# A change to a kernel

A Trainium2 kernel in raw Bass. Each change is traced through the code before it is run; then its result is given, and at the end why.

## The inputs

From the reference program:

~~~python
kernel_name = 'mk_xattn_ffn_d2_seqx_r4_0e161b'
~~~

The reference program's inputs, by name, type and shape:

~~~text
x: float32 [16, 128, 256]
ctx_1024: float32 [16, 128, 256]
mask_Bx1x1xS2_ik0: int32 [16, 1, 1, 128]
L0_xattn_Wq: float32 [256, 256]
L0_xattn_bq: float32 [256]
L0_xattn_Wk: float32 [256, 256]
L0_xattn_bk: float32 [256]
L0_xattn_Wv: float32 [256, 256]
L0_xattn_bv: float32 [256]
L0_xattn_gamma: float32 [256]
L0_xattn_beta: float32 [256]
L0_ffn_Wr: float32 [8, 256]
L0_ffn_br: float32 [8]
L0_ffn_Wl1: float32 [8, 256, 1024]
L0_ffn_bl1: float32 [8, 1024]
L0_ffn_Wl2: float32 [8, 512, 256]
L0_ffn_bl2: float32 [8, 256]
L0_ffn_biases_N: float32 [8]
L1_xattn_Wq: float32 [256, 1024]
L1_xattn_Wk: float32 [256, 1024]
L1_xattn_Wv: float32 [256, 1024]
L1_xattn_Wk_ip: float32 [256, 1024]
L1_xattn_Wv_ip: float32 [256, 1024]
L1_xattn_Wk_ap: float32 [256, 1024]
L1_xattn_Wv_ap: float32 [256, 1024]
L1_xattn_Wo: float32 [1024, 256]
L1_xattn_bo: float32 [256]
L1_xattn_rel_k: float32 [33, 64]
L1_xattn_rel_v: float32 [33, 64]
L1_xattn_alpha: float32 []
L1_xattn_beta: float32 []
L1_ffn_w1: float32 [1024, 256]
L1_ffn_conv_w: float32 [1024, 1, 3]
L1_ffn_conv_b: float32 [1024]
L1_ffn_w2: float32 [256, 1024]
~~~

## The kernel

This version passes the check below. Parts that the changes do not touch are left out, as marked.

~~~python
from contextlib import ExitStack
import numpy as np
import concourse.bass as bass
from concourse import mybir
F32 = mybir.dt.float32
BF16 = mybir.dt.bfloat16
I32 = mybir.dt.int32
U32 = mybir.dt.uint32
ALU = mybir.AluOpType
ACT = mybir.ActivationFunctionType
X = mybir.AxisListType.X
P = 128
NB = 16
D = 256
KD = D // P
NH = 16
DH0 = D // NH
STRIP = 32
HPT = P // STRIP
MT0 = NH // HPT
# ... lines 21 to 23 left out
EPS = 1e-5
TEXT, IMG = 77, 16
MAXREL = 16
NE = 8
TOPK = 2
HE = 512
KH = HE // P
ROWS_E = NB * P + P
N_TILES = (NB * P * TOPK + NE * (P - 1)) // P
class Link:
    def __init__(self, eng, sem, per):
        self.eng, self.sem, self.per, self.n, self.base = eng, sem, per, 0, 0
    def begin(self, b):
        self.base, self.n = b * self.per, 0
    def add(self, ins):
        ins.then_inc(self.sem, 1)
        self.n += 1
        assert self.n <= self.per, self.n
        return self.base + self.n
    def wait(self, count):
        apart(self.eng, self.sem, count)
# ... lines 45 to 48 left out
def since(eng, sem, count):
    if isinstance(count, int) and count <= 0:
        return
    eng.wait_ge(sem, count)
def apart(eng, sem, count):
    if not isinstance(count, int):
        count = eng.to_reg(count)
        eng.wait_ge(sem, 1)
    since(eng, sem, count)
# ... lines 58 to 82 left out
def layer0(nc, t, shared):
    with ExitStack() as ctx:
        early, used = shared["early"], [0]
        def sb(name, shape, dt=F32):
            n = int(np.prod(shape[1:]))
            if dt != F32 or used[0] + n > early.shape[1]:
                return ctx.enter_context(nc.sbuf_tensor(name, shape, dt))
            a = early[:, used[0]:used[0] + n]
            used[0] += n
            if len(shape) == 3:
                a = a.rearrange("p (a b) -> p a b", a=shape[1])
            if len(shape) == 4:
                a = a.rearrange("p (a b c) -> p a b c", a=shape[1], b=shape[2])
            return a
        def ps(name, shape, dt=F32):
            return ctx.enter_context(nc.psum_tensor(name, shape, dt))
        def sem(name):
            shared["semaphores"].append(nc.alloc_semaphore(name=name))
            return shared["semaphores"][-1]
# ... lines 102 to 105 left out
        ident, before, ones = cst("ident"), cst("before"), cst("ones")
        wq = sb("a_wq", [P, KD, MT0 * P])
        wk = sb("a_wk", [P, KD, MT0 * P])
        wv = sb("a_wv", [P, KD, D])
        wr = sb("a_wr", [P, KD, NE])
        bq = sb("a_bq", [P, MT0])
        bqs = sb("a_bqs", [P, MT0])
        bk = sb("a_bk", [P, MT0])
        bv = sb("a_bv", [P, D])
        gamma = sb("a_gamma", [P, D])
# ... lines 116 to 122 left out
        x_res = [sb(f"a_xr{p}", [P, D]) for p in range(2)]
        c_res = [sb(f"a_cr{p}", [P, D]) for p in range(2)]
        keep = [sb(f"a_keep{p}", [P, P]) for p in range(2)]
        stat = sb("a_stat", [P, 3, 6])
        agg = sb("a_agg", [P, 3, 2])
        rstd = sb("a_rstd", [P, 3, 2])
        xn = [sb(f"a_xn{p}", [P, D]) for p in range(2)]
# ... lines 130 to 143 stand in the diff
        score = sb("a_score", [P, NE])
        biased = sb("a_biased", [P, NE])
        best = sb("a_best", [P, 8])
        best_at = sb("a_best_at", [P, 8], U32)
# ... lines 148 to 171 left out
        S = [ps(f"a_S{j}", [P, MT0, P]) for j in range(HPT)]
        M = [ps(f"a_M{j}", [P, 512]) for j in range(2)]
        T = [ps(f"a_T{j}", [P, 512]) for j in range(2)]
        s_w = sem("a_weights")
        s_setup = sem("a_setup")
        s_bqs = sem("a_bqs")
# ... lines 178 to 184 stand in the diff
        s_pad = sem("a_pad")
        s_count = sem("a_count")
        l_norm, l_max, l_out, l_choose, l_list, l_fin = (sem("al_" + n) for n in "norm max out choose list final".split())
        l_norm2 = sem("al_norm2")
        l_pool = [sem(f"al_pool{k}") for k in range(3)]
        W = [(wq[:, :, :], t["L0_wqT"].rearrange("(k p) n -> p k n", p=P)),
# ... lines 191 to 194 left out
             (bv[:, :], t["L0_bv"].partition_broadcast(P)),
             (gamma[:, :], t["L0_gamma"].partition_broadcast(P)),
             (beta[:, :], t["L0_beta"].partition_broadcast(P)),
             (br[:, :], t["L0_br"].partition_broadcast(P)),
             (pick_bias[:, :], t["L0_pick_bias"].partition_broadcast(P)),
             (const[:, :], t["const"])]
        W_READY = 16 * len(W)
        def by_batch(steps):
            def run(eng):
                for b in range(4):
                    steps(b, b // 2, b % 2)
                with eng.Fori(2, NB // 2 - 2) as i:
# ... lines 207 to 211 left out
        def there(b):
            return not isinstance(b, int) or 0 <= b < NB
# ... lines 214 to 217 left out
        def _(sp):
            def store(b, p):
                sp.wait_ge(g["x1"], b + 1)
                sp.dma_start(rows_of(t["x1"], b), x1[p][:, :]).then_inc(s_x1out[p], 16)
# ... lines 222 to 229 left out
            def load_residual(b, p):
                since(sp, g["x1"], b - 1)
                sp.dma_start(x_res[p][:, :], rows_of(t["x"], b)).then_inc(s_res[p], 16)
# ... lines 233 to 249 left out
            for e in range(NE):
                n = sp.value_load(count_i[0:1, e:e + 1], min_val=0, max_val=NB * P)
                sp.dma_start(t["lists"][bass.ds(n + e * ROWS_E, P)], zeros[:, :]).then_inc(s_pad, 16)
# ... lines 253 to 256 left out
        def _(pool):
            nc.gpsimd.memset(zeros[:, :], 0.0).then_inc(s_setup, 1)
            nc.gpsimd.memset(shared["mhalf"][:, :], -0.5).then_inc(s_setup, 1)
            for p in range(2):
                nc.gpsimd.memset(va[p][:, :, :], 1.0).then_inc(s_setup, 1)
            pool.wait_ge(s_setup, 4)
            def inverse_std(link, eps, ready, done, b, k):
                apart(pool, ready, b + 1)
                link.begin(b)
                link(nc.gpsimd.tensor_scalar(rstd[:, k, 0:1], agg[:, k, 1:2], eps, None, ALU.add))
                nc.gpsimd.tensor_tensor(rstd[:, k, 1:2], rstd[:, k, 0:1], shared["mhalf"][:, :], ALU.pow).then_inc(done, 1)
            links = [Link(pool, l, 1) for l in l_pool]
            def std(n, b):
                eps, var, done = ((EPS, "var", "rstd"), (EPS0, "var1", "rstd1"), (EPS, "var2", "rstd2"))[n]
                inverse_std(links[n], eps, g[var], g[done], b, n)
            def residual(b, i, p):
                pool.wait_ge(s_res[p], 32 * (i + 1))
                nc.gpsimd.tensor_tensor(c_res[p][:, :], c_res[p][:, :], bv[:, :], ALU.add)
                nc.gpsimd.tensor_tensor(x_res[p][:, :], x_res[p][:, :], beta[:, :], ALU.add).then_inc(g["res"], 1)
            def scatter(b, p):
                apart(pool, g["slot"], b + 1)
                for k in range(TOPK):
                    nc.gpsimd.indirect_dma_start(t["lists"], bass.IndirectOffsetOnAxis(slot_i[p][:, k:k + 1], 0),
                                                 xn1[p][:, :], None).then_inc(s_sc[p], 16)
            for b in range(3):
                std(0, b)
# ... lines 283 to 292 stand in the diff
                    residual(b + 1, i + p, 1 - p)
                if there(b - 2):
                    scatter(b - 2, p)
# ... lines 296 to 299 left out
        def _(act):
# ... lines 301 to 304 left out
            nc.scalar.activation(bqs[:, :], bq[:, :], ACT.Copy, scale=SCALE0).then_inc(s_bqs, 1)
            act.wait_ge(s_bqs, 1)
            act.wait_ge(s_setup, 4)
            def project(b, p):
                act.wait_ge(g["t_mm"], b + 1)
                since(act, g["v_mm"], b - 1)
                nc.scalar.activation(tT[p][:, :, :], T[0][:, :].rearrange("p (c n) -> p c n", c=4), ACT.Copy).then_inc(g["t_sb"], 1)
            def queries(b, p):
                act.wait_ge(g["q_mm"], b + 1)
                since(act, g["s_mm"], b)
                for m in range(MT0):
                    ins = nc.scalar.activation(qT[:, m, :], M[0][:, m * P:(m + 1) * P], ACT.Identity,
                                               bias=bqs[:, m:m + 1], scale=SCALE0)
                ins.then_inc(g["q_sb"], 1)
            def values(b, p):
                act.wait_ge(g["v_mm"], b + 1)
                since(act, g["pv_mm"], 4 * (b - 1))
                nc.scalar.activation(va[p][:, :, 0:DH0], M[0][:, 0:D].rearrange("p (h d) -> p h d", h=NH), ACT.Copy)\
                    .then_inc(g["v_sb"], 1)
            def exps(b, p, h):
                act.wait_ge(g["s_sub"], 2 * b + h + 1)
                nc.scalar.activation(soft[p][h][:, :, :, :], soft[p][h][:, :, :, :], ACT.Exp).then_inc(g["s_exp"], 1)
            def probs(b, k):
                act.wait_ge(g["p_mm"], 4 * b + k + 1)
# ... lines 329 to 334 stand in the diff
                nc.scalar.activation(xn1T[:, :, :], T[1][:, 0:D].rearrange("p (c n) -> p c n", c=KD), ACT.Copy).then_inc(g["t1_sb"], 1)
            def exp_scores(b):
                act.wait_ge(g["score"], b + 1)
# ... lines 338 to 340 left out
            queries(0, 0)
            values(0, 0)
            project(1, 1)
# ... lines 344 to 349 stand in the diff
                    exp_scores(b - 2)
                if there(b + 1):
                    values(b + 1, 1 - p)
                if there(b + 2):
                    project(b + 2, p)
                if there(b):
                    for k in range(HPT):
                        probs(b, k)
                if there(b - 1):
                    next_rows(b - 1)
                if there(b + 1):
# ... lines 361 to 364 left out
        def _(pe):
            pe.wait_ge(s_w, W_READY)
            def transposes(b, i, p):
# ... lines 368 to 374 stand in the diff
                    ins = nc.tensor.transpose(T[0][:, (KD + c) * P:(KD + c + 1) * P], c_in[p][:, c * P:(c + 1) * P], ident)
                ins.then_inc(g["t_mm"], 1)
            def strips(out, w, src, done):
                for m in range(MT0):
# ... lines 379 to 382 left out
            def queries(b, p):
                pe.wait_ge(g["t_sb"], b + 1)
                since(pe, g["v_sb"], b)
# ... lines 386 to 392 stand in the diff
                for c in range(KD):
                    ins = nc.tensor.matmul(M[0][:, 0:D], tT[p][:, KD + c, :], wv[:, c, :], start=(c == 0), stop=(c == KD - 1))
                ins.then_inc(g["v_mm"], 1)
            def scores(b, p):
                pe.wait_ge(g["q_sb"], b + 1)
                pe.wait_ge(g["k_sb"], b + 1)
                since(pe, g["s_sub"], 2 * b)
                for m in range(MT0):
                    for j in range(HPT):
                        r = slice(j * STRIP, (j + 1) * STRIP)
                        ins = nc.tensor.matmul(S[j][:, m, :], qT[r, m, :], kT[r, m, :], start=True, stop=True)
                ins.then_inc(g["s_mm"], 1)
            def probabilities(b, p, k):
                pe.wait_ge(g["s_exp"], 2 * b + k // 2 + 1)
# ... lines 407 to 412 stand in the diff
                    pe.wait_ge(g["v_sb"], b + 2)
                for m in range(MT0):
                    ins = nc.tensor.transpose(bank[:, m * P:(m + 1) * P], soft[p][k // 2][:, k % 2, m, :], ident)
                ins.then_inc(g["p_mm"], 1)
            def attend(b, p, k):
# ... lines 418 to 431 stand in the diff
                for c in range(KD):
                    ins = nc.tensor.transpose(T[1][:, c * P:(c + 1) * P], xn1[p][:, c * P:(c + 1) * P], ident)
                ins.then_inc(g["t1_mm"], 1)
            def router(b):
                pe.wait_ge(g["t1_sb"], b + 1)
                for c in range(KD):
                    ins = nc.tensor.matmul(T[1][:, D:D + NE], xn1T[:, c, :], wr[:, c, :], start=(c == 0), stop=(c == KD - 1))
                ins.then_inc(g["r_mm"], 1)
            def places(b):
                pe.wait_ge(g["chosen"], b + 1)
                nc.tensor.matmul(T[1][:, D + NE:D + 2 * NE], before, chosen[:, :], start=True, stop=True)
                nc.tensor.matmul(T[1][:, D + 2 * NE:D + 3 * NE], ones, chosen[:, :], start=True, stop=True)\
# ... lines 444 to 447 left out
            values(0, 0)
            transposes(1, 0, 1)
            scores(0, 0)
# ... lines 451 to 456 stand in the diff
                    transposes(b + 2, i + 1, p)
                if there(b + 1):
                    scores(b + 1, 1 - p)
                if there(b - 2):
                    places(b - 2)
                if there(b):
                    probabilities(b, p, 0)
                for k in range(HPT):
                    if k + 1 < HPT and there(b):
                        probabilities(b, p, k + 1)
                    if k == HPT - 1 and there(b - 1):
                        next_rows(b - 1, 1 - p)
                    if there(b):
                        attend(b, p, k)
                if there(b - 1):
# ... lines 472 to 474 left out
        def _(dve):
# ... lines 476 to 481 left out
            onehot, slots, weights = shared["onehot"], shared["slots"], shared["weights"]
# ... lines 483 to 488 left out
            def keep_mask(b, p):
                since(dve, g["k_sb"], b - 1)
                nc.vector.tensor_scalar(keep[p][:, :], mask_in[p][:, :], 0.0, cst("aug"), ALU.not_equal, ALU.not_equal)\
                    .then_inc(g["keep"], 1)
            def norm_var(done):
                norm.wait(done)
                nc.vector.bn_aggr(agg[:, 0, :], stat[:, 0, :]).then_inc(g["var"], 1)
            def norm_rows(b, p):
                dve.wait_ge(g["rstd"], b + 1)
                since(dve, g["t_mm"], b - 1)
                nc.vector.tensor_scalar(xn[p][:, :], x_in[p][:, :], agg[:, 0, 0:1], rstd[:, 0, 1:2], ALU.subtract, ALU.mult)\
                    .then_inc(g["xn"], 1)
# ... lines 501 to 504 left out
            def keys(b, p):
                dve.wait_ge(g["k_mm"], b + 1)
                since(dve, g["s_mm"], b)
                dve.wait_ge(g["keep"], b + 1)
                for m in range(MT0):
                    ins = nc.vector.scalar_tensor_tensor(kT[:, m, :], M[1][:, m * P:(m + 1) * P], bk[:, m:m + 1],
                                                         keep[p][:, :], ALU.add, ALU.mult)
                ins.then_inc(g["k_sb"], 1)
            def maxima(b):
                most.begin(b)
                dve.wait_ge(g["s_mm"], b + 1)
# ... lines 516 to 522 left out
            def less_max(b, p, h, done):
                most.wait(done[h])
                since(dve, g["p_mm"], 4 * (b - 1))
                for u in range(HPT // 2):
                    j = h * (HPT // 2) + u
# ... lines 528 to 545 stand in the diff
            def out_stats(done):
                out.wait(done)
                return out.add(nc.vector.bn_stats(stat[:, 1, :], attf))
            def out_var(done):
                apart(dve, l_out, done)
# ... lines 551 to 561 stand in the diff
                norm_2.begin(b)
                norm_2(nc.vector.bn_stats(stat[:, 2, :], x1[p][:, :]))
                nc.vector.bn_aggr(agg[:, 2, :], stat[:, 2, :]).then_inc(g["var2"], 1)
            def rows_normal(b, i, p):
                dve.wait_ge(g["rstd2"], b + 1)
                since(dve, s_sc[p], 32 * i)
                nc.vector.tensor_scalar(xn1[p][:, :], x1[p][:, :], agg[:, 2, 0:1], rstd[:, 2, 1:2], ALU.subtract, ALU.mult)\
                    .then_inc(g["xn1"], 1)
            def choose_score(b):
                pick.begin(b)
                dve.wait_ge(g["r_mm"], b + 1)
                since(dve, g["esc"], b)
                return pick.add(nc.vector.tensor_tensor(score[:, :], T[1][:, D:D + NE], br[:, :], ALU.add))
            def choose_biased(done):
                pick.wait(done)
                nc.vector.tensor_reduce(negmax[:, :], score[:, :], X, ALU.max, negate=True).then_inc(g["score"], 1)
                return pick.add(nc.vector.tensor_tensor(biased[:, :], score[:, :], pick_bias[:, :], ALU.add))
            def choose_best(done):
                pick.wait(done)
                return pick.add(nc.vector.max(best[:, :], biased[:, :]))
            def choose_index(done):
                pick.wait(done)
                return pick.add(nc.vector.max_index(best_at[:, :], best[:, :], biased[:, :]))
# ... lines 585 to 593 left out
            def list_counts(b):
                place.begin(b)
                dve.wait_ge(g["pos_mm"], b + 1)
                done = place.add(nc.vector.tensor_tensor(at_row[:, :], T[1][:, D + NE:D + 2 * NE], base[:, :], ALU.add))
                nc.vector.tensor_tensor(base[:, :], T[1][:, D + 2 * NE:D + 3 * NE], base[:, :], ALU.add).then_inc(g["prefix"], 1)
                return done
            def list_rows(b, done):
                place.wait(done)
                return place.add(nc.vector.tensor_tensor(picked_row[:, :, :], hot(b),
                                                         at_row[:, :].unsqueeze(1).to_broadcast([P, TOPK, NE]), ALU.mult))
            def list_sums(b, done):
                place.wait(done)
                row = slots[:, bass.ds(b, 1), :].rearrange("p o k -> p (o k)")
                return place.add(nc.vector.tensor_reduce(row, picked_row[:, :, :], X, ALU.add))
            def list_slots(b, i, p, done):
                since(dve, s_sc[p], 32 * i)
                place.wait(done)
                row = slots[:, bass.ds(b, 1), :].rearrange("p o k -> p (o k)")
                nc.vector.tensor_copy(slot_i[p][:, :], row).then_inc(g["slot"], 1)
# ... lines 613 to 615 left out
            keys(0, 0)
            done = maxima(0)
            for h in range(2):
                less_max(0, 0, h, done)
# ... lines 620 to 656 stand in the diff
                    less_max(b + 1, 1 - p, 0, most_done)
                if behind:
                    rows_normal(b - 1, i - 1 + p, 1 - p)
                if lists:
                    row = list_counts(b - 2)
# ... lines 662 to 676 stand in the diff
            chances = cmpt[:, 0:NB * TOPK, :]
            fin(nc.vector.tensor_tensor(chances.rearrange("p (b k) e -> p b k e", b=NB), onehot[:, :, :, :],
                                        escore[:, :, :].unsqueeze(2).to_broadcast([P, NB, TOPK, NE]), ALU.mult))
            fin(nc.vector.tensor_reduce(val[:, :, :].rearrange("p b k -> p (b k)"), chances, X, ALU.add))
            fin(nc.vector.tensor_tensor(tot[:, :], val[:, :, 0], val[:, :, 1], ALU.add))
            fin(nc.vector.reciprocal(rtot[:, :], tot[:, :]))
            fin(nc.vector.tensor_tensor(weights[:, :, :], val[:, :, :], rtot[:, :].unsqueeze(2).to_broadcast([P, NB, TOPK]), ALU.mult))
            dve.wait_ge(g["slot"], NB)
            dve.wait_ge(g["prefix"], NB)
            fin(nc.vector.tensor_tensor(count[:, :], base[:, :], cst("list"), ALU.subtract))
# ... lines 687 to 690 left out
            fin(nc.vector.tensor_tensor(cmp8[:, :, :], cst("upto").rearrange("p (a b) -> p a b", a=NE),
                                        ntile[:, :].unsqueeze(1).to_broadcast([P, NE, NE]), ALU.mult))
            fin(nc.vector.tensor_reduce(tile_end[:, :], cmp8[:, :, :], X, ALU.add))
            fin(nc.vector.tensor_tensor(tile_start[:, :], tile_end[:, :], ntile[:, :], ALU.subtract))
            fin(nc.vector.scalar_tensor_tensor(shift[:, :], tile_start[:, :], -float(P), cst("list"), ALU.mult, ALU.add))
# ... lines 696 to 713 left out
def experts(nc, t, shared):
    with ExitStack() as ctx:
        def sb(name, shape, dt=F32):
            return ctx.enter_context(nc.sbuf_tensor(name, shape, dt))
        def ps(name, shape, dt=F32):
            return ctx.enter_context(nc.psum_tensor(name, shape, dt))
        def sem(name):
            shared["semaphores"].append(nc.alloc_semaphore(name=name))
            return shared["semaphores"][-1]
        a, z = CONST_AT["ident"]
        ident = shared["const"][:, a:z]
        w1, w2, b1, b2 = (shared[n] for n in ("w1", "w2", "b1", "b2"))
        tile_expert, tile_row = shared["tile_expert"], shared["tile_row"]
        rows = [sb(f"b_rows{p}", [P, D]) for p in range(2)]
        rowsT = [sb(f"b_rowsT{p}", [P, KD, P]) for p in range(2)]
        gate = [sb(f"b_gate{p}", [P, HE]) for p in range(2)]
        up = [sb(f"b_up{p}", [P, HE]) for p in range(2)]
        hidT = [sb(f"b_hidT{p}", [P, KH, P]) for p in range(2)]
        out = [sb(f"b_out{p}", [P, D]) for p in range(2)]
        G = [ps(f"b_G{p}", [P, HE]) for p in range(2)]
        U = [ps(f"b_U{p}", [P, HE]) for p in range(2)]
# ... lines 735 to 740 stand in the diff
        g = {n: sem("b_" + n) for n in names.split()}
        def by_tile(steps):
            def run(eng):
                for n in range(4):
                    steps(n, n // 2, n % 2)
                with eng.Fori(2, (N_TILES - 3) // 2) as i:
# ... lines 747 to 751 left out
        def there(n):
            return not isinstance(n, int) or 0 <= n < N_TILES
        block = ctx.enter_context(nc.Block())
        @block.sync
        def _(sp):
            def load(n, p):
                at = tile_row[0:1, n:n + 1] if isinstance(n, int) else tile_row[0:1, bass.ds(n, 1)]
                row = sp.value_load(at, min_val=0, max_val=NE * ROWS_E - P)
                since(sp, g["rt_mm"], n - 1)
                sp.dma_start(rows[p][:, :], t["lists"][bass.ds(row, P)]).then_inc(s_in[p], 16)
# ... lines 762 to 764 left out
            def steps(n, i, p):
                load(n, p)
                if there(n - 3):
# ... lines 768 to 774 left out
        def _(pool):
            def steps(n, i, p):
                pool.wait_ge(g["silu"], n + 1)
                pool.wait_ge(g["up"], n + 1)
                nc.gpsimd.tensor_tensor(up[p][:, :], up[p][:, :], gate[p][:, :], ALU.mult).then_inc(g["hid"], 1)
            by_tile(steps)(pool)
        @block.scalar
        def _(act):
            def rows_sb(n, i, p):
                act.wait_ge(g["rt_mm"], n + 1)
                since(act, g["u_mm"], n - 1)
                nc.scalar.activation(rowsT[p][:, :, :], RT[:, :, :], ACT.Copy).then_inc(g["rt_sb"], 1)
# ... lines 787 to 792 stand in the diff
            rows_sb(1, 0, 1)
            def steps(n, i, p):
                if there(n + 2):
# ... lines 796 to 798 left out
                nc.scalar.activation(hidT[p][:, :, :], HT[:, :, :], ACT.Copy).then_inc(g["ht_sb"], 1)
                if there(n + 1):
                    activate(n + 1, 1 - p)
            by_tile(steps)(act)
        def expert_of(eng, n):
            at = tile_expert[0:1, n:n + 1] if isinstance(n, int) else tile_expert[0:1, bass.ds(n, 1)]
# ... lines 805 to 811 stand in the diff
                for c in range(KD):
                    ins = nc.tensor.transpose(RT[:, c, :], rows[p][:, c * P:(c + 1) * P], ident)
                ins.then_inc(g["rt_mm"], 1)
            def first_products(n, p, dst, at, free, done):
# ... lines 816 to 818 left out
                for c in range(KD):
                    w = w1[:, bass.ds(e, 1), c, at:at + HE].rearrange("p o n -> p (o n)")
# ... lines 821 to 824 left out
            def ups(n, p):
                first_products(n, p, U, HE, g["up"], g["u_mm"])
# ... lines 827 to 830 left out
            def steps(n, i, p):
                if there(n + 2):
                    transposes(n + 2, i + 1, p)
                if there(n + 1):
# ... lines 835 to 837 left out
                for k in range(KH):
                    ins = nc.tensor.transpose(HT[:, k, :], up[p][:, k * P:(k + 1) * P], ident)
                ins.then_inc(g["ht_mm"], 1)
                if there(n + 1):
# ... lines 842 to 845 left out
                for k in range(KH):
                    w = w2[:, bass.ds(e, 1), k, :].rearrange("p o n -> p (o n)")
                    ins = nc.tensor.matmul(Y[:, :], hidT[p][:, k, :], w, start=(k == 0), stop=(k == KH - 1))
                ins.then_inc(g["y_mm"], 1)
# ... lines 850 to 856 stand in the diff
                since(dve, g["hid"], n - 1)
                bias = b1[:, bass.ds(e, 1), :].rearrange("p o n -> p (o n)")
                nc.vector.tensor_tensor(gate[p][:, :], G[p][:, :], bias[:, 0:HE], ALU.add).then_inc(g["gate"], 1)
                dve.wait_ge(g["u_mm"], n + 1)
# ... lines 861 to 866 stand in the diff
                e = expert_of(dve, n)
                dve.wait_ge(g["y_mm"], n + 1)
                since(dve, s_out[p], 16 * i)
                nc.vector.tensor_tensor(out[p][:, :], Y[:, :], b2[:, bass.ds(e, 1), :].rearrange("p o n -> p (o n)"), ALU.add)\
# ... lines 871 to 873 left out
INNER = NH * DH1
MT1 = INNER // P
# ... lines 876 to 882 left out
L1_EARLY = ["Wq", "Wk0", "Wk1", "Wk2", "Wv0", "Wv1"]
HS = NH // 2
MS = MT1 // 2
# ... lines 886 to 889 left out
class Turns:
    def __init__(self):
        self.n, self.bank = 0, 0
    def begin(self, b, p):
        n = b * TURNS + TURNS_AHEAD - NO_BANDS
        if not isinstance(b, int) or b == NB - 2:
            self.n, self.bank = n, p
        else:
            assert b in (0, NB - 1) or (self.n == n and self.bank == p), (b, self.n, n)
    def next(self):
        n, k = self.n, self.bank
        self.n, self.bank = n + 1, 1 - k
        return n, k
def attention1(nc, t, shared):
    with ExitStack() as ctx:
        def sb(name, shape, dt=F32):
            return ctx.enter_context(nc.sbuf_tensor(name, shape, dt))
        def ps(name, shape, dt=F32):
            return ctx.enter_context(nc.psum_tensor(name, shape, dt))
        def sem(name):
            shared["semaphores"].append(nc.alloc_semaphore(name=name))
            return shared["semaphores"][-1]
        const = shared["const"]
        def cst(name):
            a, z = CONST_AT[name]
            return const[:, a:z]
# ... lines 916 to 922 stand in the diff
        relv = sb("c_relv", [2 * NREL, 2 * DH1])
        bo = sb("c_bo", [P, D])
        alphas = sb("c_alphas", [P, 2])
        tanhs = sb("c_tanhs", [P, 2])
        coef = sb("c_coef", [P, NS, NH])
# ... lines 928 to 937 left out
        agg = [sb(f"c_agg{p}", [P, 2]) for p in two]
        rstd = [sb(f"c_rstd{p}", [P, 2]) for p in two]
        xn = [sb(f"c_xn{p}", [P, D]) for p in two]
        xT = sb("c_xT", [P, KD, 2, P])
        cT = sb("c_cT", [P, KD, 2, P])
        qT = sb("c_qT", [P, MT1, 2, P])
        kT = sb("c_kT", [P, MT1, 2, P])
# ... lines 945 to 952 left out
        pT = [sb(f"c_pT{k}", [P, 4, P]) for k in two]
# ... lines 954 to 958 left out
        S = ps("c_S", [P, NH, P])
        T = [ps(f"c_T{k}", [P, 512]) for k in two]
# ... lines 961 to 978 left out
        l_front, l_sum, l_pool = (sem("cl_" + n) for n in "front sum pool".split())
# ... lines 980 to 983 left out
        def sheared(d, at, step, parts, width):
            part, head, _ = d.ap
# ... lines 986 to 1002 left out
        def _(sp):
            def load(b, p):
                sp.dma_start(c_in[p][:, :], rows_of(t["ctx"], b)).then_inc(s_in[p], 16)
                sp.dma_start(x_in[p][:, :], rows_of(t["x1"], b)).then_inc(s_in[p], 16)
# ... lines 1007 to 1028 left out
            sp.wait_ge(s_clear, 16 * 2 * NH)
            rel_in(0, 0, 0)
            def steps(b, i, p, first, last):
                if p == 0 and not last_pair(i):
                    if first:
                        sp.wait_ge(g["xn"], 2)
# ... lines 1035 to 1048 left out
        def _(pool):
# ... lines 1050 to 1058 left out
            def inverse_std(b, p):
# ... lines 1060 to 1062 left out
                nc.gpsimd.tensor_tensor(rstd[p][:, 1:2], rstd[p][:, 0:1], shared["mhalf"][:, :], ALU.pow).then_inc(g["rstd"], 1)
# ... lines 1064 to 1101 left out
        def _(act):
            for name in ("Wv2", "Wo"):
                act.dma_start(weights[name], t["L1_" + name].rearrange("(k p) n -> p k n", p=P)).then_inc(s_late, 16)
# ... lines 1105 to 1107 left out
            def empty(dst, view, **kw):
                n, k = turns.next()
                act.wait_ge(g["filled"], n + 1)
                nc.scalar.activation(dst, view(T[k]), ACT.Copy, **kw).then_inc(g["emptied"], 1)
# ... lines 1112 to 1137 left out
            def exps(b, p, h):
                act.wait_ge(g["s_sub"], 2 * b + h + 1)
                hs = slice(h * HS, (h + 1) * HS)
                nc.scalar.activation(soft[p][:, hs, :], soft[p][:, hs, :], ACT.Exp).then_inc(g["s_exp"], 1)
# ... lines 1142 to 1144 left out
            def attended(b):
                for h in two:
                    act.wait_ge(g["o_mm"], 2 * b + h + 1)
                    nc.scalar.activation(attT[:, h * MS:(h + 1) * MS, :], O[h][:, :, :], ACT.Copy).then_inc(g["o_sb"], 1)
# ... lines 1149 to 1188 left out
        def _(pe):
            pe.wait_ge(shared["s_layer1"], 16 * len(L1_EARLY))
# ... lines 1191 to 1208 left out
            def rows(i):
                pe.wait_ge(g["xn"], 2 * i + 2)
# ... lines 1211 to 1242 left out
            def scores(b, p):
                for h in two:
# ... lines 1245 to 1250 left out
                    ins.then_inc(g["s_mm"], 1)
            def attend(b, p):
# ... lines 1253 to 1255 left out
                def weighted(k, n):
# ... lines 1257 to 1259 left out
                    for j in range(4):
                        head = 4 * k + j
# ... lines 1262 to 1265 left out
                    ins.then_inc(g["pv_mm"], 1)
# ... lines 1267 to 1328 left out
        def _(dve):
            dve.wait_ge(s_setup, 1)
            nc.vector.memset(coef[:, 0, :], 1.0).then_inc(s_alpha, 1)
            for s in range(1, NS):
                nc.vector.tensor_scalar(coef[:, s, :], tanhs[:, s - 1:s].to_broadcast([P, NH]), 1.0, None, ALU.add).then_inc(s_alpha, 1)
            dve.wait_ge(s_alpha, NS)
            front = Link(dve, l_front, 2)
# ... lines 1336 to 1341 left out
            def rows(b, i, p):
# ... lines 1343 to 1353 left out
                nc.vector.bn_aggr(agg[p][:, :], stat[p][:, :]).then_inc(g["var"], 1)
            def rows_normal(b, p):
                dve.wait_ge(g["rstd"], b + 1)
                nc.vector.tensor_scalar(xn[p][:, :], x2[p][:, :], agg[p][:, 0:1], rstd[p][:, 1:2], ALU.subtract, ALU.mult)\
                    .then_inc(g["xn"], 1)
# ... lines 1359 to 1362 left out
            def less_max(b, i, p, h):
# ... lines 1364 to 1369 left out
                dve.wait_ge(g["s_mm"], 2 * b + h + 1)
# ... lines 1371 to 1383 left out
                ins.then_inc(g["s_sub"], 1)
            def shares(b, p, h):
                hs = slice(h * HS, (h + 1) * HS)
                sum_l.begin(2 * b + h)
                dve.wait_ge(g["s_exp"], 2 * b + h + 1)
# ... lines 1389 to 1393 left out
                nc.vector.tensor_tensor(share[:, :, hs], share[:, :, hs], coef[:, :, hs], ALU.mult).then_inc(g["share"], 1)
# ... lines 1395 to 1431 left out
MH = HID // P
# ... lines 1433 to 1436 left out
def feed_forward(nc, t, shared, out):
    with ExitStack() as ctx:
        def sb(name, shape, dt=F32):
            return ctx.enter_context(nc.sbuf_tensor(name, shape, dt))
        def ps(name, shape, dt=F32):
            return ctx.enter_context(nc.psum_tensor(name, shape, dt))
        def sem(name):
            shared["semaphores"].append(nc.alloc_semaphore(name=name))
            return shared["semaphores"][-1]
# ... lines 1446 to 1449 left out
        ident, ones = cst("ident"), cst("ones")
# ... lines 1451 to 1453 left out
        w1, w2 = wi[0][:, :].rearrange("p (k n) -> p k n", k=KD), wi[1][:, :].rearrange("p (k n) -> p k n", k=MH)
# ... lines 1455 to 1462 left out
        agg = sb("d_agg", [P, 2])
        rstd = sb("d_rstd", [P, 2])
        xn = sb("d_xn", [P, D])
# ... lines 1466 to 1471 left out
        row = [sb(f"d_row{k}", [P, P]) for k in two]
# ... lines 1473 to 1487 left out
        l_w, l_front, l_conv, l_q = (sem("dl_" + n) for n in "weights front conv quant".split())
# ... lines 1489 to 1529 left out
        def _(pool):
# ... lines 1531 to 1533 left out
            nc.gpsimd.tensor_copy(ident_b[:, :], ident).then_inc(s_id, 1)
            lk = Link(pool, l_pool, 1)
            def inverse_std(b):
# ... lines 1537 to 1539 left out
                nc.gpsimd.tensor_tensor(rstd[:, 1:2], rstd[:, 0:1], shared["mhalf"][:, :], ALU.pow).then_inc(g["rstd"], 1)
            by_batch(lambda b, *_: inverse_std(b))(pool)
        @block.scalar
        def _(act):
# ... lines 1544 to 1546 left out
            def front(b):
                act.wait_ge(g["xt_mm"], b + 1)
                since(act, g["h_mm"], b)
                nc.scalar.activation(xiT[:, :, :], XT[:, :, :], ACT.Copy).then_inc(g["xt_sb"], 1)
                act.wait_ge(g["row_mm"], b + 1)
                since(act, g["h"], b)
                nc.scalar.activation(row[0][:, :], B[:, 0:P], ACT.Copy).then_inc(g["row_sb"], 1)
# ... lines 1554 to 1564 left out
            def second(b):
                act.wait_ge(g["row2_mm"], b + 1)
                since(act, g["gi"], b)
                nc.scalar.activation(row[1][:, :], B[:, P:2 * P], ACT.Copy).then_inc(g["row2_sb"], 1)
# ... lines 1569 to 1579 left out
        def _(pe):
# ... lines 1581 to 1584 left out
            def front(b, i, p):
# ... lines 1586 to 1618 left out
        def _(dve):
# ... lines 1620 to 1632 left out
            def front(b, i, p):
# ... lines 1634 to 1636 left out
                nc.vector.bn_aggr(agg[:, :], stat[:, :]).then_inc(g["var"], 1)
                dve.wait_ge(g["rstd"], b + 1)
# ... lines 1639 to 1648 left out
                nc.vector.tensor_scalar(diag[0][:, :], ident, unit[:, 0:1], wunit[:, 0:1], ALU.mult, ALU.mult).then_inc(g["xi"], 1)
# ... lines 1650 to 1667 left out
            def quantise(b, i, p):
# ... lines 1669 to 1675 left out
                nc.vector.tensor_scalar(diag[1][:, :], ident, peak[:, 3:4], None, ALU.mult).then_inc(g["diag2"], 1)
# ... lines 1677 to 1692 left out
            def steps(b, i, p, first, last):
# ... lines 1694 to 1698 left out
                if not (isinstance(b, int) and b + 2 >= NB):
                    front(b + 2, i + 1, p)
# ... lines 1701 to 1708 left out
def build(nc, t, out, phases="ABC"):
    with ExitStack() as ctx:
        def sb(name, shape, dt=F32):
            return ctx.enter_context(nc.sbuf_tensor(name, shape, dt))
        shared = {
# ... lines 1714 to 1717 left out
            "weights": sb("weights", [P, NB, TOPK]),
            "tile_rows": sb("tile_rows", [P, NB, TOPK], I32),
            "tile_expert": sb("tile_expert", [P, N_TILES], I32),
            "tile_row": sb("tile_row", [P, N_TILES], I32),
# ... lines 1722 to 1728 stand in the diff
        for n, name in enumerate(L1_EARLY):
            weights[name] = shared["early"][:, n * size:(n + 1) * size].rearrange("p (k n) -> p k n", n=INNER)
        def load_layer1(eng):
# ... lines 1732 to 1748 stand in the diff
            layer0(nc, t, shared)
            release_semaphores(nc, shared)
            experts(nc, t, shared)
        layer1(nc, t, shared, out)
def strip_columns(w):
    a = np.zeros((w.shape[1], NH, STRIP), w.dtype)
    a[:, :, :DH0] = w.T.reshape(w.shape[1], NH, DH0)
    return a.reshape(w.shape[1], NH * STRIP)
def strip_bias(b, mask_row):
    a = np.zeros((NH, STRIP), b.dtype)
    a[:, :DH0] = b.reshape(NH, DH0)
    a[:, DH0] = mask_row
    return np.ascontiguousarray(a.reshape(MT0, P).T)
def pair_blocks(a):
    r, c = a.shape
# ... lines 1764 to 1803 left out
~~~

## The check

Each version is built for the chip and then run in the instruction-level simulator with its race detector on. The run must end, and the outputs must be finite and agree with the reference within bounds. A version can fail by a data race, a semaphore race, a deadlock, NaN or inf, wrong values, a read of memory that it has not written, or a refusal by the build. The simulator fills memory that was never written with NaN and refuses most reads of bytes that still belong to an earlier tile.

## Change 1, to the kernel above

~~~diff
--- before.py
+++ after.py
@@ -130,14 +130,14 @@
         tT = [sb(f"a_tT{p}", [P, 4, P]) for p in range(2)]
         qT = sb("a_qT", [P, MT0, P])
         kT = sb("a_kT", [P, MT0, P])
-        va = [sb(f"a_va{p}", [P, NH, DH0 + 1]) for p in range(2)]
+        va = [sb(f"a_va{p}", [P, NH, STRIP]) for p in range(2)]
         soft = [[sb(f"a_soft{p}{h}", [P, HPT // 2, MT0, P]) for h in range(2)] for p in range(2)]
         top = sb("a_top", [P, HPT, MT0])
         pT = [sb(f"a_pT{k}", [P, MT0, P]) for k in range(2)]
+        oT = sb("a_oT", [P, MT0, P])
         den = sb("a_den", [P, NH])
         att = sb("a_att", [P, NH, DH0])
         attf = att[:, :, :].rearrange("p h d -> p (h d)")
-        y = sb("a_y", [P, D])
         x1 = [sb(f"a_x1{p}", [P, D]) for p in range(2)]
         xn1 = [sb(f"a_xn1{p}", [P, D]) for p in range(2)]
         xn1T = sb("a_xn1T", [P, KD, P])
@@ -178,7 +178,7 @@
         s_in = [sem(f"a_in{p}") for p in range(2)]
         s_res = [sem(f"a_res{p}") for p in range(2)]
         s_x1out = [sem(f"a_x1out{p}") for p in range(2)]
-        names = ("keep var rstd xn t_mm t_sb q_mm q_sb k_mm k_sb v_mm v_sb s_mm s_sub s_exp p_mm p_sb pv_mm att var1 rstd1 "
+        names = ("keep var rstd xn t_mm t_sb q_mm q_sb k_mm k_sb v_mm v_sb s_mm s_sub s_exp p_mm p_sb pv_mm ot_sb ot_mm att var1 rstd1 "
                  "x1 var2 rstd2 xn1 t1_mm t1_sb r_mm score esc pos_mm chosen prefix slot res")
         g = {n: sem("a_" + n) for n in names.split()}
         s_sc = [sem(f"a_scatter{p}") for p in range(2)]
@@ -283,10 +283,10 @@
             pool.wait_ge(s_w, W_READY)
             residual(0, 0, 0)
             def steps(b, i, p):
+                if there(b + 3):
+                    std(0, b + 3)
                 if there(b - 1):
                     std(1, b - 1)
-                if there(b + 3):
-                    std(0, b + 3)
                 if there(b - 1):
                     std(2, b - 1)
                 if there(b + 1):
@@ -329,6 +329,10 @@
                 since(act, g["pv_mm"], 4 * b + k - 1)
                 nc.scalar.activation(pT[k % 2][:, :, :], (T[0], M[0])[k % 2][:, :].rearrange("p (h n) -> p h n", h=MT0), ACT.Copy)\
                     .then_inc(g["p_sb"], 1)
+            def attended(b):
+                act.wait_ge(g["pv_mm"], 4 * b + 4)
+                since(act, g["ot_mm"], b)
+                nc.scalar.activation(oT[:, :, :], M[1][:, :].rearrange("p (m n) -> p m n", m=MT0), ACT.Copy).then_inc(g["ot_sb"], 1)
             def next_rows(b):
                 act.wait_ge(g["t1_mm"], b + 1)
                 since(act, g["r_mm"], b)
@@ -344,6 +348,8 @@
             for h in range(2):
                 exps(0, 0, h)
             def steps(b, i, p):
+                if there(b - 1):
+                    attended(b - 1)
                 if there(b + 1):
                     queries(b + 1, 1 - p)
                 if there(b - 2):
@@ -368,7 +374,7 @@
                 pe.wait_ge(g["xn"], b + 1)
                 pe.wait_ge(s_in[p], 48 * (i + 1))
                 since(pe, g["t_sb"], b)
-                since(pe, g["p_sb"], 4 * b - 9)
+                since(pe, g["att"], b - 2)
                 for c in range(KD):
                     nc.tensor.transpose(T[0][:, c * P:(c + 1) * P], xn[p][:, c * P:(c + 1) * P], ident)
                 for c in range(KD):
@@ -386,7 +392,7 @@
                 since(pe, g["p_sb"], 4 * (b - 1))
                 strips(M[0], wq, [tT[p][:, c, :] for c in range(KD)], g["q_mm"])
             def keys(b, p):
-                since(pe, g["att"], b - 1)
+                since(pe, g["ot_sb"], b - 1)
                 strips(M[1], wk, [tT[p][:, KD + c, :] for c in range(KD)], g["k_mm"])
             def values(b, p):
                 pe.wait_ge(g["q_sb"], b + 1)
@@ -407,6 +413,8 @@
                 bank = (T[0], M[0])[k % 2]
                 if k > 1:
                     pe.wait_ge(g["p_sb"], 4 * b + k - 1)
+                if k == 0:
+                    since(pe, g["att"], b)
                 if k == 0 and there(b + 2):
                     pe.wait_ge(g["t_sb"], b + 3)
                 if k == 1 and there(b + 1):
@@ -418,14 +426,20 @@
                 pe.wait_ge(g["p_sb"], 4 * b + k + 1)
                 if k == 0:
                     pe.wait_ge(g["v_sb"], b + 1)
-                    since(pe, g["att"], b)
+                    since(pe, g["ot_sb"], b)
                     if there(b + 1):
                         pe.wait_ge(g["k_sb"], b + 2)
                 for m in range(MT0):
                     head = m * HPT + k
-                    ins = nc.tensor.matmul(M[1][:, head * (DH0 + 1):(head + 1) * (DH0 + 1)], pT[k % 2][:, m, :],
-                                           va[p][:, head, :], start=True, stop=True)
+                    ins = nc.tensor.matmul(M[1][k * STRIP:(k + 1) * STRIP, m * P:(m + 1) * P], va[p][:, head, :],
+                                           pT[k % 2][:, m, :], start=True, stop=True, tile_position=(0, k * STRIP))
                 ins.then_inc(g["pv_mm"], 1)
+            def attention(b):
+                pe.wait_ge(g["ot_sb"], b + 1)
+                pe.wait_ge(g["p_sb"], 4 * b + 3)
+                for m in range(MT0):
+                    ins = nc.tensor.transpose(T[0][:, m * P:(m + 1) * P], oT[:, m, :], ident)
+                ins.then_inc(g["ot_mm"], 1)
             def next_rows(b, p):
                 pe.wait_ge(g["xn1"], b + 1)
                 since(pe, g["prefix"], b)
@@ -451,6 +465,9 @@
             def steps(b, i, p):
                 if there(b + 1):
                     queries(b + 1, 1 - p)
+                if there(b - 1):
+                    attention(b - 1)
+                if there(b + 1):
                     keys(b + 1, 1 - p)
                     values(b + 1, 1 - p)
                 if there(b + 2):
@@ -528,18 +545,16 @@
                     ins = nc.vector.tensor_tensor(soft[p][h][:, u, :, :], S[j][:, :, :],
                                                   top[:, j, :].unsqueeze(2).to_broadcast([P, MT0, P]), ALU.subtract)
                 ins.then_inc(g["s_sub"], 1)
-            o = M[1][:, 0:NH * (DH0 + 1)].rearrange("p (h d) -> p h d", h=NH)
+            o = T[0][:, :].rearrange("p (h d) -> p h d", h=NH)
             def denominators(b):
                 out.begin(b)
-                dve.wait_ge(g["pv_mm"], 4 * b + 4)
+                dve.wait_ge(g["ot_mm"], b + 1)
                 return out.add(nc.vector.reciprocal(den[:, :], o[:, :, DH0]))
             def attention_out(done):
                 out.wait(done)
                 nc.vector.tensor_tensor(att[:, :, :], o[:, :, 0:DH0], den[:, :].unsqueeze(2).to_broadcast([P, NH, DH0]), ALU.mult)\
                     .then_inc(g["att"], 1)
             def out_rows(b, p):
-                out.begin(b)
-                out.n = 1
                 dve.wait_ge(g["res"], b + 1)
                 dve.wait_ge(g["att"], b + 1)
                 return out.add(nc.vector.tensor_tensor(attf, attf, c_res[p][:, :], ALU.add))
@@ -551,11 +566,11 @@
                 nc.vector.bn_aggr(agg[:, 1, :], stat[:, 1, :]).then_inc(g["var1"], 1)
             def rows_scaled(b):
                 dve.wait_ge(g["rstd1"], b + 1)
-                return out.add(nc.vector.scalar_tensor_tensor(y[:, :], attf, agg[:, 1, 0:1], gamma[:, :], ALU.subtract, ALU.mult))
+                return out.add(nc.vector.scalar_tensor_tensor(attf, attf, agg[:, 1, 0:1], gamma[:, :], ALU.subtract, ALU.mult))
             def rows_out(b, i, p, done):
                 since(dve, s_x1out[p], 16 * i)
                 out.wait(done)
-                nc.vector.scalar_tensor_tensor(x1[p][:, :], y[:, :], rstd[:, 1, 1:2], x_res[p][:, :], ALU.mult, ALU.add)\
+                nc.vector.scalar_tensor_tensor(x1[p][:, :], attf, rstd[:, 1, 1:2], x_res[p][:, :], ALU.mult, ALU.add)\
                     .then_inc(g["x1"], 1)
             def rows_stats(b, p):
                 dve.wait_ge(g["x1"], b + 1)
@@ -620,37 +635,30 @@
             norm_in(2, 1, 0)
             def steps(b, i, p):
                 front, ahead, behind, lists = there(b + 3), there(b + 1), there(b - 1), there(b - 2)
-                if behind:
-                    rows = out_rows(b - 1, 1 - p)
                 if lists:
                     best = choose_score(b - 2)
-                if behind:
-                    rows = out_stats(rows)
-                if lists:
-                    best = choose_biased(best)
-                if behind:
-                    out_var(rows)
-                if lists:
-                    best = choose_best(best)
                 if front:
                     stats = norm_stats(b + 3, i + 1 + p, 1 - p)
                 if lists:
-                    best = choose_index(best)
+                    best = choose_biased(best)
                 if front:
                     norm_var(stats)
                 if lists:
+                    best = choose_index(choose_best(best))
                     choose(b - 2, choose_hot(b - 2, best))
+                if behind:
+                    attention_out(denominators(b - 1))
+                    out_var(out_stats(out_rows(b - 1, 1 - p)))
                 if ahead:
                     keys(b + 1, 1 - p)
+                if front:
+                    norm_rows(b + 3, 1 - p)
                 if behind:
                     rows = rows_scaled(b - 1)
                 if front:
-                    norm_rows(b + 3, 1 - p)
+                    keep_mask(b + 3, 1 - p)
                 if behind:
                     rows_out(b - 1, i - 1 + p, 1 - p, rows)
-                if front:
-                    keep_mask(b + 3, 1 - p)
-                if behind:
                     rows_stats(b - 1, 1 - p)
                 if ahead:
                     most_done = maxima(b + 1)
@@ -662,15 +670,7 @@
                 if ahead:
                     less_max(b + 1, 1 - p, 1, most_done)
                 if lists:
-                    row = list_rows(b - 2, row)
-                if there(b):
-                    dens = denominators(b)
-                if lists:
-                    row = list_sums(b - 2, row)
-                if there(b):
-                    attention_out(dens)
-                if lists:
-                    list_slots(b - 2, i - 1, p, row)
+                    list_slots(b - 2, i - 1, p, list_sums(b - 2, list_rows(b - 2, row)))
             by_batch(steps)(dve)
             dve.wait_ge(g["esc"], NB)
             dve.wait_ge(g["chosen"], NB)
@@ -735,6 +735,7 @@
         RT = ps("b_RT", [P, KD, P])
         HT = ps("b_HT", [P, KH, P])
         Y = ps("b_Y", [P, D])
+        s_b2 = sem("b_bias")
         s_in = [sem(f"b_in{p}") for p in range(2)]
         s_out = [sem(f"b_out_{p}") for p in range(2)]
         names = "rt_mm rt_sb g_mm u_mm gate silu up hid ht_mm ht_sb y_mm y_sb"
@@ -787,6 +788,7 @@
             def activate(n, p):
                 act.wait_ge(g["gate"], n + 1)
                 nc.scalar.activation(gate[p][:, :], gate[p][:, :], ACT.Silu).then_inc(g["silu"], 1)
+            act.dma_start(b2, t["L0_bl2"].partition_broadcast(P)).then_inc(s_b2, 16)
             shared["load_layer1"](act)
             rows_sb(0, 0, 0)
             activate(0, 0)
@@ -805,7 +807,7 @@
             return eng.value_load(at, min_val=0, max_val=NE - 1)
         @block.tensor
         def _(pe):
-            pe.wait_ge(shared["s_experts"], 16 * 4)
+            pe.wait_ge(shared["s_experts"], 16 * 3)
             def transposes(n, i, p):
                 pe.wait_ge(s_in[p], 16 * (i + 1))
                 since(pe, g["rt_sb"], n)
@@ -850,7 +852,7 @@
             by_tile(steps)(pe)
         @block.vector
         def _(dve):
-            dve.wait_ge(shared["s_experts"], 16 * 4)
+            dve.wait_ge(shared["s_experts"], 16 * 3)
             def hidden(n, i, p):
                 e = expert_of(dve, n)
                 dve.wait_ge(g["g_mm"], n + 1)
@@ -861,6 +863,7 @@
                 since(dve, g["ht_mm"], n - 1)
                 nc.vector.tensor_tensor(up[p][:, :], U[p][:, :], bias[:, HE:2 * HE], ALU.add).then_inc(g["up"], 1)
             hidden(0, 0, 0)
+            dve.wait_ge(s_b2, 16)
             def steps(n, i, p):
                 if there(n + 1):
                     hidden(n + 1, i + p, 1 - p)
@@ -916,7 +919,8 @@
         ident = cst("ident")
         weights = dict(shared["layer1"])
         weights["Wv2"] = sb("c_wv2", [P, KD, INNER])[:, :, :]
-        weights["Wo"] = sb("c_wo", [P, MT1, D])[:, :, :]
+        weights["Wo"] = shared["b2"]
+        assert NE == MT1
         wq, wo = weights["Wq"], weights["Wo"]
         wk, wv = ([weights[f"W{n}{s}"] for s in range(NS)] for n in "kv")
         relk = sb("c_relk", [P, 2 * NREL])
@@ -1722,7 +1726,7 @@
             "semaphores": [],
             "s_experts": ctx.enter_context(nc.semaphore("s_experts")),
             "s_layer1": ctx.enter_context(nc.semaphore("s_layer1")),
-            "early": sb("early", [P, len(L1_EARLY) * KD * INNER]),
+            "early": sb("early", [P, len(L1_EARLY) * KD * INNER + NE * D]),
         }
         size = KD * INNER
         shared["layer1"] = weights = {}
@@ -1732,17 +1736,17 @@
             for name, dst in weights.items():
                 eng.dma_start(dst, t["L1_" + name].rearrange("(k p) n -> p k n", p=P)).then_inc(shared["s_layer1"], 16)
         shared["load_layer1"] = load_layer1
+        shared["b2"] = shared["early"][:, len(L1_EARLY) * size:].rearrange("p (e d) -> p e d", e=NE)
         t["lists"] = nc.dram_tensor("expert_lists", (NE * ROWS_E, D), F32, kind="Internal").ap()
         t["expert_out"] = nc.dram_tensor("expert_out", (N_TILES * P, D), F32, kind="Internal").ap()
         t["x1"] = nc.dram_tensor("rows_after_attention", (NB, P, D), F32, kind="Internal").ap()
         t["x3"] = nc.dram_tensor("rows_after_attention_1", (NB, P, D), F32, kind="Internal").ap()
         with ExitStack() as moe:
-            for name, shape in (("w1", [P, NE, KD, 2 * HE]), ("w2", [P, NE, KH, D]), ("b1", [P, NE, 2 * HE]), ("b2", [P, NE, D])):
+            for name, shape in (("w1", [P, NE, KD, 2 * HE]), ("w2", [P, NE, KH, D]), ("b1", [P, NE, 2 * HE])):
                 shared[name] = moe.enter_context(nc.sbuf_tensor("moe_" + name, shape, F32))
             def load_experts(eng):
                 s = shared["s_experts"]
                 eng.dma_start(shared["b1"][:, :, :], t["L0_bl1"].partition_broadcast(P)).then_inc(s, 16)
-                eng.dma_start(shared["b2"][:, :, :], t["L0_bl2"].partition_broadcast(P)).then_inc(s, 16)
                 eng.dma_start(shared["w1"][:, :, :, :], t["L0_Wl1"].rearrange("e (k p) n -> p e k n", p=P)).then_inc(s, 16)
                 eng.dma_start(shared["w2"][:, :, :, :], t["L0_Wl2"].rearrange("e (k p) n -> p e k n", p=P)).then_inc(s, 16)
             shared["load_experts"] = load_experts
~~~

### Trace

1. The hunks in order.
- Buffers: `va` widens from 17 to 32 columns per head, `oT` is new, `y` goes.
- Semaphores: `ot_sb` and `ot_mm` join `names`.
- Pool: `std(0, b + 3)` moves ahead of `std(1, b - 1)`.
- ACT: new `attended` (M[1] to `oT`), run first in a step for b-1.
- PE: `transposes` waits `att`, `keys` waits `ot_sb`, `probabilities` k=0 waits `att`, `attend` writes M[1] by strips with `tile_position`. New `attention` transposes `oT` into T[0], between `queries` and `keys`.
- DVE: `o` is in T[0], `denominators` waits `ot_mm`, attention output moves to the next step, the order is rearranged, and `attf` is updated in place instead of `y`.
- Experts: `b2` moves into `early`, loaded by ACT with `s_b2`. `s_experts` counts 3.
- `attention1`: `Wo` shares the `b2` bytes. `early` grows by NE*D, and `moe_b2` goes.

2. Shape of the new product. `M[1][k * STRIP:(k + 1) * STRIP, m * P:(m + 1) * P]` is 32 x 128. The stationary `va[p][:, head, :]` is 128 x 32 and the moving `pT[k % 2][:, m, :]` is 128 x 128, so out = va.T @ pT fits. Output starts are partitions 0, 32, 64, 96, and the column tile equals the start partition, as the Trainium skill's TensorE page requires. The row tile is 0 because both operands start at partition 0. Width 4*128 = 512 fp32 is one bank. This is legal by that rule.

3. Do the four `start=True` products in one quadrant hurt each other? Per the Trainium skill's PSUM page, `first_mm` clears bits over the bank and quadrant, not data. Each product is a single start/stop matmul on its own columns, so nothing accumulates later. Closed.

4. Layout. `oT[k*32+d, m, n]` transposed gives T[0][n, m*128 + k*32 + d]. With head = m*4+k, that is head*32 + d. `o` splits 512 columns into 16 heads of 32. Column DH0 = 16 holds the product with a ones column, because `memset(va[p][:, :, :], 1.0)` covers all 32 columns and `values` overwrites only 0:16. The denominator is right, and no byte of `va`, M[1] or `oT` is unwritten.

5. M[1] ownership, middle trip b=5. `keys(6)` waits `ot_sb` >= 5, meaning attended(4) has read M[1]. `attended(4)` waits `pv_mm` >= 20, all strips of batch 4. DVE `keys(6)` reads after `k_mm` 7. `attend(5, k=0)` waits `ot_sb` >= 5 and `k_sb` >= 7. ACT, DVE and PE accesses to this bank are ordered. `oT` reuse: attended(4) waits `ot_mm` >= 4, so attention(3) has read it.

6. T[0] ownership, b=5. PE order is `queries(6)`, `attention(4)`, `keys(6)`, `values(6)`, `transposes(7)`, `scores(6)`, then probabilities(5).
- `attention(4)` waits `p_sb` >= 19: probs(4, 2), the last T[0] user of batch 4, has been read.
- An older `project(6)` reader was covered at `probabilities(4, 0)` by `t_sb` >= 7.
- `transposes(7)` waits `att` >= 5: the DVE has finished `o` of batch 4. That also implies the removed `p_sb` >= 4*7-9 = 19, through attention(4).
- `probabilities(5, 0)` waits `att` >= 5 and `t_sb` >= 8.

So ACT and DVE never read this bank beside a PE write.
First trips: `transposes(2)` has count 0 and no attention has run. At step 1, attention(0) waits `p_sb` >= 3. Last: at b=16, `queries(17)` and `keys(17)` are skipped, while `attended(15)` waits `pv_mm` 64 and attention(15) waits `ot_sb` 16. Steps for b-2 already exist on these engines, so the shared driver must reach step 17.

7. Could the new order deadlock? For step b:
- ACT opens with `attended(b-1)`, which needs only step b-1 of PE.
- PE `attention(b-1)` needs that, and `queries(b+1)` before it needs `t_sb` b+2 and `v_sb` b+1 from ACT's previous step.
- DVE reaches `denominators(b-1)` after `choose_score(b-2)`, which needs `r_mm` from router(b-2), and after `norm_stats(b+3)`.
- PE `transposes(b+2)` needs `att` b and `xn` b+3, the latter from the DVE's previous step.
- DVE `keys(b+1)` needs `k_mm`, issued by PE before `transposes`.
- ACT `exp_scores(b-2)` needs `score`, which the DVE makes before waiting for attention.

No edge points back. Later, PE's last `attend` of b sits behind `next_rows(b-1)`, which needs `xn1`. The DVE reaches that after `less_max` of scores(b+1), already issued. No cycle appears in the printed lines. SP's order of loads is left out; the DVE still asks for `norm_stats` before `x1(b-1)`, as it did before.

8. Pool order. The DVE now produces `var` for b+3 in `norm_var` before `var1` in `out_var`, and waits `rstd` in `norm_rows` before `rstd1` in `rows_scaled`. Pool serves 0, 1, 2 in the same order. `residual(b-1)` was issued in Pool step b-2, so `out_rows(b-1)` finds `res` >= b.

9. Link `out`. Per batch the adds are reciprocal 1, `out_rows` 2, `out_stats` 3, `rows_scaled` 4. The old code set `out.n = 1` after `begin` to reach the same numbers, because the batch spanned two steps. Now `begin(b-1)` and all four adds are in one step, so the removed reset loses nothing.

10. In-place `attf`. `out_rows` waits `att`. `out_stats` waits add 2. `out_var` waits add 3, and `rstd1` follows from it, so the stats read has finished before `rows_scaled` overwrites. `rows_out` waits add 4. The next `attention_out` overwrites `att` only after `rows_stats` waited `x1`. `den` is rewritten after `out_rows` waited `att`. The Trainium skill's VectorE page says the DRAIN does not make a same-engine read-after-write safe; each such read here has its wait.

11. Other DVE moves. `keep_mask(b+3)` waits `k_sb` >= b+2, which `keys(b+1)` just above it supplies. The `pick` and `place` chains keep `pick.wait(done)` and `place.wait(done)` at each stage. `norm_rows(b+3)` waits `t_mm` >= b+2, PE's previous step.

12. `b2`. `early` gains 2048 floats per partition, and layer 0 may place its own buffers there. The load is issued inside `experts`, beside `load_layer1`, which overwrites other parts of `early` at the same phase. It covers [P, 8, 256], disjoint from the six weight slices. The only printed reader is the DVE in `steps`, after `dve.wait_ge(s_b2, 16)`; `hidden(0)` uses `b1` only. `load_experts` keeps three DMAs, matching 16*3 in both waits. `s_b2` has a single producer.

13. `Wo`. The `attention1` block loads it into the same bytes, after the experts' block. The assertion NE == MT1 makes the shape [P, MT1, D]. The DMA is in the later block, whose predecessor's DVE reads of `b2` ended in the experts' block. Whether some left-out line orders the blocks further is not visible, but `Wv2` likewise reuses freed bytes from the earlier phase.

14. Space. In the MoE phase `early` adds 8 KiB and `moe_b2` frees 8 KiB. Layer 0 adds 2 KiB for `oT` and 1920 bytes per parity pair part for `va`, drops 1 KiB of `y`, and can place up to 8 KiB more inside `early`. `attention1` drops `c_wo`. `feed_forward` carries 8 KiB more; its total cannot be formed.

15. Correction to step 14: `va` grows by 16*15*4 = 960 bytes each, 1920 for both.

16. Weighing. No fault was found. The riskiest new access is the DVE's read of `o` in T[0] while PE and ACT also use that bank; `since(pe, g["att"], b - 2)` in `transposes` and `since(pe, g["att"], b)` in `probabilities` close it. Residual doubt lies in the left-out SP order and the `feed_forward` space. The forecast is a pass.

Verdict before the run: it passes the check (chance of passing: 86 in 100).

### Result

The version passed the check.

## Why change 1 passed

A near version failed with a data race:

~~~text
PsumBankConflict: PSUM bank conflict (core 0): DVE READ(a_T0) and the earlier PE WRITE(a_T0) both use PSUM bank 6, partitions 0-31, and nothing orders them: the earlier instruction is PE instruction #1236 and engine DVE is only synchronized with PE instructions through #1230.
Prior Instruction I-2163 :  PE Matmult out=[dt.float32@a_T0_set+384:[[512, 128], [1, 128]]] in=[dt.float32@const_set:[[674, 128], [1, 128]], dt.float32@early_set+11978:[[14336, 128], [1, 128]]] start_tensor_calc=True stop_tensor_calc=True is_transpose=True tile_size=(128, 128) tile_position=(0, 0)  update:S[a_p_mm]++1
[cut]
~~~

From that version to this one:

~~~diff
--- before.py
+++ after.py
@@ -414,4 +414,6 @@
                 if k > 1:
                     pe.wait_ge(g["p_sb"], 4 * b + k - 1)
+                if k == 0:
+                    since(pe, g["att"], b)
                 if k == 0 and there(b + 2):
                     pe.wait_ge(g["t_sb"], b + 3)
~~~

It holds because PE cannot start the next batch's transposes in T[0] while the DVE still reads `o` there. `attention(b - 1)` fills T[0]; `denominators` and `attention_out` read it, and `att` reaches b after the last read. For b up to 13, `transposes(b + 2)` waits `since(pe, g["att"], b - 2)` with its own index, so `att` >= b. At b = 14 and 15, `there(b + 2)` is false and that call is skipped. At b = 14, `scores(15)` still waits `k_sb` >= 16, which the DVE's `keys(15)` gives after `attention_out` of batch 13. At b = 15 `scores` is skipped too, and only the lines `if k == 0:` and `since(pe, g["att"], b)` hold back `probabilities(b, p, 0)`, which writes the same bank.

The near version lacks just those lines. Its message names a DVE READ of a_T0 and an earlier PE WRITE, a transpose with `update:S[a_p_mm]++1` that starts at column 384. That fits the fourth transpose of a `probabilities` call. The DVE was synchronized through #1230 and the writer is #1236. Likely this is b = 15: two `places` matmuls and four transposes after `attention` make six, if waits are not counted. The message does not print b.

The rule is in the message, and the Trainium skill's PSUM page says that two engines in one bank and quadrant collide. The simulator pass is not a chip run.

The trace in hindsight. The forecast was right. Step 6 decided it, and step 16 named `since(pe, g["att"], b)` in `probabilities`. Step 6 worked b = 5, where `transposes(7)` already demands `att` >= 5 and the line is redundant; its last trip was b = 16. It did not show that b = 14 and 15 lack `transposes`, nor that b = 15 also lacks `scores`, which is where the line is needed. Step 13 rested on left-out lines for the block order and guessed that `Wv2` "reuses freed bytes"; steps 7 and 14 left open the SP order and the `feed_forward` space. The pass settles, for the simulator, that the build fits and the run ends without a reported race.

To carry over. When a result moves into a PSUM bank that other pipelined writers share, check each writer's wait on the reader in the last trips as well, where a guarded call such as `transposes(b + 2)` and its wait drop out.
